# A change to a kernel

A Trainium2 kernel in raw Bass. Each change is traced through the code before it is run; then its result is given, and at the end why.

## The inputs

From the reference program:

~~~python
kernel_name = 'mk_macaron_d2_jaxref_r4_bed7a2'
~~~

The reference program's inputs, by name, type and shape:

~~~text
L0_attn_x: float32 [1, 4096, 256]
L0_attn_Wq: float32 [256, 256]
L0_attn_Wk: float32 [256, 256]
L0_attn_Wv: float32 [256, 256]
L0_attn_Wo: float32 [256, 256]
L0_attn_fmq_w: float32 [32, 32]
L0_attn_fmq_b: float32 [32]
L0_attn_fmk_w: float32 [32, 32]
L0_attn_fmk_b: float32 [32]
L0_attn_rms_w: float32 [32]
L0_ffn_router_w: float32 [8, 256]
L0_ffn_router_b: float32 [8]
L0_ffn_w_up: float32 [8, 512, 256]
L0_ffn_w_down: float32 [8, 256, 512]
L0_ffn_shared_w_up: float32 [1, 512, 256]
L0_ffn_shared_w_down: float32 [1, 256, 512]
L1_attn_Wqvk: float32 [256, 768]
L1_attn_Wo: float32 [256, 256]
L1_ffn_W_fc: float32 [1024, 256]
L1_ffn_W_proj: float32 [256, 1024]
~~~

## The kernel

This version passes the check below. Parts that the changes do not touch are left out, as marked.

~~~python
from contextlib import ExitStack
import concourse.bass as bass
from concourse import mybir
P = 128
D = 256
DC = D // P
EPS = 1e-5
F32 = mybir.dt.float32
F32R = mybir.dt.float32r
BF16 = mybir.dt.bfloat16
U32 = mybir.dt.uint32
ALU = mybir.AluOpType
ACT = mybir.ActivationFunctionType
AX_X = mybir.AxisListType.X
class Scope:
    def __init__(self, nc, ctx, stage):
        self.nc, self.ctx, self.stage = nc, ctx, stage
# ... lines 18 to 23 left out
    def sb(self, name, shape, dt=F32):
        return self.ctx.enter_context(self.nc.sbuf_tensor(f"{self.stage}_{name}", shape, dt))
    def ps(self, name, shape, dt=F32):
        return self.ctx.enter_context(self.nc.psum_tensor(f"{self.stage}_{name}", shape, dt))
    def sem(self, name):
        self.sems.append(self.nc.alloc_semaphore(name=f"{self.stage}_{name}"))
        return self.sems[-1]
BLOCK = 512
BLOCKS = 23
CONSTANTS = ("ident", "cols", "iota")
# ... lines 34 to 82 left out
def stage_norm(nc, core, stage, x1, x2, weights):
    T, x = core["T"], core["x"]
    RING = 4
    G = T // RING
    with ExitStack() as ctx:
        s = Scope(nc, ctx, stage)
# ... lines 89 to 96 left out
        def _(sp):
            for n, (dst, src, _, _) in enumerate(weights):
                sp.dma_start(dst[:, :], src).then_inc(weights_in[n], 16)
# ... lines 100 to 106 left out
        def tiles(eng, step):
            for k in range(RING):
                step(0, k, "first")
# ... lines 110 to 136 left out
        def _(pe):
            def transposes(t, k):
                pe.wait_ge(xn_ready, t + 1)
                for c in range(DC):
                    mm = pe.transpose(tr[k][:, c, :], xn[:, k, c * P:(c + 1) * P], core["ident"][:, :])
# ... lines 142 to 150 left out
def stage_route(nc, core, stage, x1, x2, xn, route, router, weights, load=None):
    T, x = core["T"], core["x"]
    RING = 4
    G = T // RING
    E = router["E"]
    with ExitStack() as ctx:
        s = Scope(nc, ctx, stage)
# ... lines 158 to 175 left out
        before = s.sb("before", [P, P])
# ... lines 177 to 179 left out
        slot = s.sb("slot", [P, 2, T])
        many = s.sb("many", [P, E, E])
        fills, base = s.sb("fills", [P, E]), s.sb("base", [P, E])
        ends = [s.sb(f"ends{k}", [P, 2 * E]) for k in range(2)]
# ... lines 184 to 201 left out
        def _(sp):
# ... lines 203 to 207 left out
            for n, (dst, src, _, _) in enumerate(weights):
                sp.dma_start(dst[:, :], src).then_inc(weights_in[n], 16)
# ... lines 210 to 216 left out
        def _(pool):
            for k in range(2):
                pool.memset(run[k][:, 0:T, :], 0.0).then_inc(cleared, 1)
                pool.memset(ends[k][:, 0:E], 0.0).then_inc(cleared, 1)
# ... lines 221 to 229 left out
        def _(dve):
# ... lines 231 to 291 left out
            dve.tensor_reduce(ends[0][:, E:2 * E], many[:, :, :], AX_X, ALU.add).then_inc(sstep, 1)
            n += 2
            for k, shift in enumerate((1, 2, 4)):
                a, b = ends[k % 2], ends[(k + 1) % 2]
# ... lines 296 to 299 left out
            dve.tensor_scalar(base[:, :], ends[1][:, E - 1:2 * E - 1], float(BLOCK), None, ALU.mult).then_inc(sstep, 1)
            dve.tensor_tensor(passed[:, :, :], iota[:, 0:BLOCKS].unsqueeze(2).broadcast_to([P, BLOCKS, E]),
                              ends[1][:, E:2 * E].unsqueeze(1).broadcast_to([P, BLOCKS, E]), ALU.is_ge).then_inc(sstep, 1)
# ... lines 303 to 311 left out
            for k in range(2):
                dve.tensor_reduce(slot[:, k, :], pick[:, k, :, :], AX_X, ALU.add).then_inc(sstep, 1)
            dve.tensor_copy(route["expert"][:, :], expert[:, 1, :]).then_inc(sstep, 1)
            dve.wait_ge(sstep, n + 10)
            dve.tensor_copy(route["slot"][:, :, :], slot[:, :, :]).then_inc(sstep, 1)
# ... lines 317 to 334 left out
        def _(pe):
            def transposes(t):
                pe.wait_ge(xn_ready, t + 1)
                for c in range(DC):
                    mm = pe.transpose(tr[t % RING][:, c, :], xn[:, t, c * P:(c + 1) * P], core["ident"][:, :])
# ... lines 340 to 347 left out
            def turn(n):
                for j in range(RING):
                    mm = pe.matmul(lgp[:, n * RING + j, :], lgT[:, j * P:(j + 1) * P], core["ident"][0:E, 0:E], start=True, stop=True)
                mm.then_inc(turned, 1)
# ... lines 352 to 356 left out
            for t in range(T):
# ... lines 358 to 360 left out
                if t % RING == RING - 1:
                    logits(t // RING)
                    if t >= RING:
                        pe.wait_ge(lgT_done, t // RING)
                        turn(t // RING - 1)
            pe.wait_ge(lgT_done, G)
            turn(G - 1)
# ... lines 368 to 374 left out
def stage_experts(nc, core, stage, x1, x2, xn, route, first_up, first_dn, up_dram, dn_dram, NE, gather):
    T, x = core["T"], core["x"]
    F = up_dram.shape[2] // DC
    FT = F // P
    TT = BLOCK // P
    G = T // TT
    N = BLOCK
    slots_x, slots_y = route["slots_x"], route["slots_y"]
    with ExitStack() as ctx:
        s = Scope(nc, ctx, stage)
# ... lines 385 to 431 left out
        def _(pool):
            for t in range(T):
                for k in range(2):
                    at = bass.IndirectOffsetOnAxis(ap=route["slot"][:, k, t:t + 1], axis=0)
                    pool.indirect_dma_start(slots_x[:, :], at, xn[:, t, :], None).then_inc(scattered, 16)
# ... lines 437 to 451 left out
            for t in range(T if gather else 0):
                if t >= RING:
                    pool.wait_ge(added, t - RING + 1)
                for k in range(2):
                    at = bass.IndirectOffsetOnAxis(ap=route["slot"][:, k, t:t + 1], axis=0)
                    pool.indirect_dma_start(y_in[t % RING][:, k, :], None, slots_y[:, :], at).then_inc(y_got[t % RING], 16)
        @block.tensor
        def _(pe):
            def ups(n, parts, first):
                for f in range(FT):
                    if not first:
# ... lines 463 to 475 left out
            def downs(n, first):
                for f in range(FT - 1):
                    pe.wait_ge(h_split, n * FT + f + 1)
                    for u in range(2):
                        if f == 0 and not first:
# ... lines 481 to 489 left out
            def transposes(j, k):
# ... lines 491 to 493 left out
                for c in range(DC):
                    for t in range(TT):
                        mm = pe.transpose(tr[c][:, t * P:(t + 1) * P], xr[k][:, t, c * P:(c + 1) * P], core["ident"][:, :])
                mm.then_inc(tr_done, 1)
            for g in range(G):
                at = slice(g * N, (g + 1) * N)
                v1, v2 = ([v[:, c, at] for c in range(DC)] for v in (x1, x2))
# ... lines 501 to 514 left out
        def _(act):
            def silus(n, first):
                for f in range(FT):
                    act.wait_ge(hp_ready, n * FT + f + 1)
                    if not first:
# ... lines 520 to 572 left out
def stage_spikes(nc, core, stage, x1, x2, fc, pj, out_dram=None):
    T, x = core["T"], core["x"]
    STEPS, BETA, THRESHOLD = 5, 0.9, 1.0
    F = fc[0].shape[1] // DC
    FT = F // P
    HT = 4
    TT = 4
    G = T // TT
    N = TT * P
    L = 2 + 3 * (STEPS - 1)
    with ExitStack() as ctx:
        s = Scope(nc, ctx, stage)
# ... lines 585 to 604 left out
        def _(pe):
            with pe.Fori(0, G) as g:
                for half in range(FT // HT):
                    for f in range(HT):
# ... lines 609 to 611 left out
                        for w, v in ((fc1, x1), (fc1, x2), (fc2, x1)):
                            for c in range(DC):
                                at = c * F + (half * HT + f) * P
                                mm = pe.matmul(hp[f][:, :], w[:, at:at + P], v[:, c, bass.ts(g, N)],
# ... lines 616 to 618 left out
                    for f in range(HT):
# ... lines 620 to 622 left out
                        at = (half * HT + f) * D
                        for t in range(TT):
                            for k, (a, b) in enumerate(((h1, pj1), (h1, pj2), (h2, pj1))):
                                mm = pe.matmul(yp[:, t, 0:D], a[:, f, t * P:(t + 1) * P], b[:, at:at + D],
# ... lines 627 to 630 left out
        def _(act):
            act.sem_inc(act_done, HT)
            act.sem_inc(relu_done, 2)
            act.sem_inc(y_ready, 1)
# ... lines 635 to 666 left out
        def _(dve):
            dve.sem_inc(h_split, HT)
            dve.sem_inc(h_used, HT)
            dve.sem_inc(y_free, 1)
            def first(g):
# ... lines 672 to 687 left out
            chain = [first]
            for k in range(1, STEPS):
                chain += [decay(y if k == 1 else mem), reset(y if k == 1 else mem), count]
            chain.append(add_to_x)
            def neuron_steps(g, todo):
# ... lines 693 to 696 left out
                if L - 1 in todo:
                    dve.wait_ge(neuron, g * L + L)
                    dve.sem_inc(y_free, 1)
            with dve.Fori(0, G) as i:
                neuron_steps(i, range(L))
def wait_if(eng, sem, value):
    if not isinstance(value, int) or value > 0:
        eng.wait_ge(sem, value)
def stage_linear_attention(nc, core, stage, ins, slots_y, slot, share):
# ... lines 706 to 709 left out
    with ExitStack() as ctx:
        s = Scope(nc, ctx, stage)
        RING, PART, AHEAD = 8, 4, 6
# ... lines 713 to 731 left out
        o, sq, on, oT = s.sb("o", [P, 2, D]), s.sb("sq", [P, 2, D]), s.sb("on", [P, 2, D]), s.sb("oT", [P, DC, P])
# ... lines 733 to 744 left out
        names = ("xn_ready", "tr_done", "xT_done", "q_ready", "k_ready", "v_ready", "q_done", "k_done", "v_done",
                 "kt_ready", "kt_done", "a_ready", "masked", "o_ready", "o_done", "sq_done", "S_done", "ss_done",
# ... lines 747 to 758 left out
        def _(sp):
            for dst, src in ((w_nat[0], ins["lwq"]), (w_nat[1], ins["lwk"]), (wv, ins["lwv"]), (wo_raw, ins["lwo"])):
                sp.dma_start(dst[:, :, :], src.rearrange("p (c n) -> p c n", c=DC)).then_inc(w_in, 16)
            for dst, src in ((b_raw[0], ins["lbq"]), (b_raw[1], ins["lbk"]), (rms, ins["lrms"]), (keep, ins["keep_kq"])):
                sp.dma_start(dst[:, :], src).then_inc(w_in, 16)
# ... lines 764 to 770 left out
        def _(pool):
            pool.memset(half_neg[:, :], -0.5).then_inc(half_set, 1)
            pool.wait_ge(half_set, 1)
            def gather(t):
                if t >= RING:
                    pool.wait_ge(added, t - RING + 1)
                for k in range(2):
                    at = bass.IndirectOffsetOnAxis(ap=slot[:, k, t:t + 1], axis=0)
                    pool.indirect_dma_start(y_in[t % RING][:, k, :], None, slots_y[:, :], at).then_inc(y_got[t % RING], 16)
            def part_rstd(q):
                at = slice(q * PART, (q + 1) * PART)
                pool.wait_ge(var_done, q + 1)
                pool.tensor_tensor(ln["rstd"][:, at], var[:, at], half_neg[:, 0:PART], ALU.pow).then_inc(rstd_done, 1)
# ... lines 784 to 795 left out
        def _(pe):
            pe.wait_ge(w_in, 16 * 8)
            pe.wait_ge(fm_in, 16 * 2 * 4)
            for n, dst in enumerate((qp, kp)):
                for c in range(DC):
                    for j in range(DC):
                        mm = pe.matmul(dst[:, c * DC + j, :], w_nat[n][:, j, c * P:(c + 1) * P], blocks[n][:, :],
# ... lines 803 to 805 left out
            def x_transposes(t, k):
                pe.wait_ge(m["xn_ready"], t + 1)
                wait_if(pe, m["v_done"], t)
                for c in range(DC):
                    mm = pe.transpose(trp[:, c, :], xn[:, k, c * P:(c + 1) * P], core["ident"][:, :])
                mm.then_inc(m["tr_done"], 1)
            def qk(t, k):
                pe.wait_ge(m["xT_done"], t + 1)
                for n, (dst, read, ready) in enumerate(((qp, "q_done", "q_ready"), (kp, "k_done", "k_ready"))):
                    wait_if(pe, m[read], t)
                    wf = w_feat[n][:, :, :, :, :].rearrange("p c h s e -> p c (h s e)")
                    for f in range(NP):
                        for c in range(DC):
                            mm = pe.matmul(dst[:, f, :], wf[:, c, f * P:(f + 1) * P], xT[:, k, c, :],
# ... lines 820 to 825 left out
            def k_transposes(t, k):
                pe.wait_ge(m["k_done"], t + 1)
                pe.wait_ge(m["S_done"], t * 2 + 2)
                for f in range(NP):
                    mm = pe.transpose(ktp[:, f, :], kf[:, k, f, :], core["ident"][:, :])
                mm.then_inc(m["kt_ready"], 1)
            def inside(t, k):
# ... lines 833 to 835 left out
                for f in range(NP):
                    for odd in range(2):
                        r = slice(DF * odd, DF * odd + DF)
                        mm = pe.matmul(ap[odd][:, f, :], kf[r, k, f, :], qf[r, k, f, :], start=True, stop=True)
                        if f == NP - 1:
                            mm.then_inc(m["a_ready"], 1)
# ... lines 842 to 857 left out
            def o_transposes(t, k):
                pe.wait_ge(m["on_done"], t + 1)
                wait_if(pe, m["x_done"], t)
                for c in range(DC):
                    mm = pe.transpose(oTp[:, c, :], on[:, k, c * P:(c + 1) * P], core["ident"][:, :])
# ... lines 863 to 872 left out
            def step(t, k, has_next, _):
                if has_next:
                    x_transposes(t + 1, 1 - k)
                inside(t, k)
                if has_next:
                    qk(t + 1, 1 - k)
                first = isinstance(t, int) and t == 0
                if not first:
                    o_transposes(t - 1, 1 - k)
                if has_next:
                    values(t + 1, 1 - k)
                outputs(t, k)
                if not first:
                    project(t - 1)
                if has_next:
# ... lines 888 to 892 left out
        def _(act):
# ... lines 894 to 919 left out
            def step(t, k, has_next, _):
                if has_next:
                    front(t + 1, 1 - k)
                o_out(t, k)
                if has_next:
# ... lines 925 to 927 left out
        def _(dve):
# ... lines 929 to 931 left out
            dve.sem_inc(m["S_done"], 1)
# ... lines 933 to 944 left out
            def part_var(q):
                at = slice(q * PART, (q + 1) * PART)
                mean_sum, mean_diff, dev_sum, diff_sq = (tmp[:, n, at] for n in range(4))
                dve.wait_ge(raw_done, (q + 1) * PART)
                dve.tensor_tensor(mean_sum, raw[:, at, 1], raw[:, at, 4], ALU.add).then_inc(ln_step, 1)
                dve.tensor_tensor(mean_diff, raw[:, at, 1], raw[:, at, 4], ALU.subtract).then_inc(ln_step, 1)
                dve.tensor_tensor(dev_sum, raw[:, at, 2], raw[:, at, 5], ALU.add).then_inc(ln_step, 1)
                dve.wait_ge(ln_step, 6 * q + 3)
                dve.tensor_scalar(ln["mean"][:, at], mean_sum, 0.5, None, ALU.mult).then_inc(ln_step, 1)
# ... lines 954 to 957 left out
                dve.tensor_tensor(var[:, at], dev_sum, diff_sq, ALU.add).then_inc(var_done, 1)
# ... lines 959 to 975 left out
            def mask(t, k):
                wait_if(dve, m["o_ready"], t - 1)
                for half in range(2):
                    dve.wait_ge(m["a_ready"], t * 2 + half + 1)
# ... lines 980 to 1005 left out
            def step(t, k, has_next, has_two):
                first = isinstance(t, int) and t == 0
# ... lines 1008 to 1010 left out
                if not first:
                    oT_out(t - 1)
                if has_next:
                    v_out(t + 1, 1 - k)
                add_S(t)
                if not first:
# ... lines 1017 to 1025 left out
def stage_softmax_attention(nc, core, stage, ins):
# ... lines 1027 to 1029 left out
    qk_parts = nc.dram_tensor(f"{stage}_qk_parts", (2, 2, H * HD, Tok), F32, kind="Internal").ap()
    with ExitStack() as ctx:
        s = Scope(nc, ctx, stage)
        o_all = s.sb("o_all", [P, T, H, HD])
        with ExitStack() as mid:
            sv = Scope(nc, mid, f"{stage}v")
            v = sv.sb("v", [P, T, H, HD])
            softmax_project(nc, core, f"{stage}p", ins, qk_parts, v, H, HD)
            softmax_heads(nc, core, f"{stage}h", ins, qk_parts, v, o_all, H, HD)
        softmax_output(nc, core, f"{stage}o", ins, o_all, H, HD)
def softmax_project(nc, core, stage, ins, qk_parts, v, H, HD):
    T, x = core["T"], core["x"]
    TT = 4
    G = T // TT
    N = TT * P
    with ExitStack() as ctx:
        s = Scope(nc, ctx, stage)
# ... lines 1047 to 1059 left out
        def groups(eng, step):
            step(0, 0, "first")
# ... lines 1062 to 1066 left out
        def _(sp):
            sp.dma_start(w[:, :, :], ins["swqvk"].rearrange("p (c n) -> p c n", c=DC)).then_inc(w_in, 16)
            with sp.Fori(0, G) as g:
                for j in range(4):
                    sp.wait_ge(m["part2"], g * 4 + (j + 1))
                    dst = qk_parts[j // 2, :, (j % 2) * P:(j % 2 + 1) * P, bass.ts(g, N)]
                    sp.dma_start(dst.rearrange("a p n -> p a n"), parts[j][:, :, :].bitcast(F32)).then_inc(stored[j], 16)
# ... lines 1074 to 1076 left out
        def _(pe):
            pe.wait_ge(w_in, 16)
            def transposes(t, k):
                pe.wait_ge(m["xn_ready"], t + 1)
                wait_if(pe, m["xT_done"], t - 1)
                for c in range(DC):
                    mm = pe.transpose(trp[k][:, c, :], xn[:, k, c * P:(c + 1) * P], core["ident"][:, :])
# ... lines 1084 to 1119 left out
                    wait_if(act, stored[j], g * 16)
                    act.activation(parts[j][:, 0, :], qp[j][:, :], ACT.Copy).then_inc(m["part1"], 1)
                    if position != "last":
                        xT_out(g * TT + (TT + j), j % 2, 1 - k, j)
            groups(act, step)
        @block.vector
        def _(dve):
            dve_stats(dve, x, T, ln)
            def normalise(t, k):
                wait_if(dve, m["tr_done"], t - 1)
                dve_normalise(dve, xn[:, k, :], x, ln, t).then_inc(m["xn_ready"], 1)
            for t in range(TT):
                normalise(t, t % 2)
            def step(g, k, position):
                if position != "last":
                    normalise(g * TT + TT, 0)
                for j in range(4):
                    n = g * 4 + j
                    dve.wait_ge(m["part1"], n + 1)
                    dve.tensor_tensor(parts[j][:, 1, :], qp[j][:, :], parts[j][:, 0, :].bitcast(F32),
                                      ALU.subtract).then_inc(m["part2"], 1)
                    if position != "last" and j < TT - 1:
                        normalise(g * TT + (TT + j + 1), (j + 1) % 2)
                for j in range(TT):
                    t = g * TT + j
                    dve.wait_ge(m["v_ready"], t + 1)
                    dve.tensor_copy(v[:, t, :, :], vp[j % 2][:, :, :]).then_inc(m["v_done"], 1)
            groups(dve, step)
def heads_plan(G, TG, LAG, LEAD):
    steps = [(g, kt) for g in range(G) for kt in range(TG * (g + 1))]
    NS, N = len(steps), TG * P
    tiles = [(t, c) for t in range(TG * G) for c in range(t // TG + 1)]
    ends = {g: max(i for i, s in enumerate(steps) if s[0] == g) for g in range(G)}
    full = 65 + 2 * N / 0.96
    def columns(g, kt):
        return N - max(0, kt - TG * g) * P
    def width(t, c):
        return min(N, (t + 1) * P - c * N)
    def reduce_cost(t, c):
        return 65 + 2 * width(t, c) / 0.96 + (320 if t % TG == TG - 1 and c == t // TG else 0)
    order = [(0, *i) for i in tiles[LEAD:]] + [(1, *i) for i in tiles[:LEAD]]
    total = sum(reduce_cost(t, c) for _, t, c in order)
    work = [330 + 204 + 330 * columns(*s) / N for s in steps]
# ... lines 1163 to 1169 stand in the diff
            cols = columns(g, kt)
            pe = max(pe, exp_end[-2])
            while True:
                started = slot_end[-2] <= pe
                late = n < NS and done < due[i] - 2 * full or i == NS - 1 and n < NS
                if late:
                    pe = max(pe, slot_end[-2])
# ... lines 1177 to 1186 stand in the diff
                    rel, t, c = order[n]
                    at[i].append((rel, "max", t, c))
# ... lines 1189 to 1196 stand in the diff
                slot_end.append(dve + 60)
            pe += 100 + 230 * cols / N + (110 if kt >= TG * g else 0)
            for h in range(2):
                act = max(act, pe + 200) + 55 + 0.86 * cols
                exp_end.append(act + 60)
            j = (i - LAG) % NS
            if (period or i >= LAG) and j in ends.values():
                act += 400
                outs.append((act + 300, period - (i < LAG), steps[j][0]))
            pe = max(pe, exp_end[-2 * LAG - 1]) + 107 + 427 * min(1, columns(*steps[j]) / (N // 2))
    return steps, [i[1:] for items in at for i in items if i[0] == 1], at, ends
def softmax_heads(nc, core, stage, ins, qk_parts, v, o_all, H, HD):
    T = core["T"]
    Tok = T * P
    PAIRS = H // 2
    TG = 4
    G = T // TG
    N = TG * P
    M = HD + 1
    KA, KS = 3 * HD, 3 * HD + 2
# ... lines 1217 to 1223 stand in the diff
    load_at = {6 + 10 * piece: piece for piece in range(PIECES)}
    def spans(step):
        g, kt = steps[step]
        lo = max(0, kt - TG * g) * P
        return [(qh, max(lo - qh * HN, 0)) for qh in range(2) if lo < (qh + 1) * HN]
    evict = {i: g for g, i in enumerate(group_end)}
    def ends_group(item):
        return item[1] == "max" and item[2] % TG == TG - 1 and item[3] == item[2] // TG
    DONE = (-1, "out", G - 1, 0)
    def takes(item):
        return 1
    def here(items, has_prev, has_next):
        return [i for i in items if (has_next or i[0] <= 0) and (has_prev or i[0] >= 0)]
    def ring(has_prev, has_next):
        place, n = {}, 0
        for items in at:
            for item in here(items, has_prev, has_next):
                place[item] = n
                n += takes(item) + (PAD if item == DONE else 0)
        return place, n
    PAD = 0
    PAD = -ring(True, True)[1] % A_RING
    places = {(hp, hn): ring(hp, hn)[0] for hp in (False, True) for hn in (False, True)}
    NPRO = sum(takes((0, *i)) for i in first)
    NB0, NB = ring(False, True)[1], ring(True, True)[1]
    def ring_base(pair):
        return NPRO if isinstance(pair, int) and pair == 0 else NPRO + (NB0 - NB) + pair * NB
    def ring_slot(pair, off):
        return (NPRO + off) % A_RING if isinstance(pair, int) and pair == 0 else (NPRO + NB0 + off) % A_RING
    def first_places():
        n = 0
        for item in first:
            yield n, item
            n += takes((0, *item))
    with ExitStack() as ctx:
        s = Scope(nc, ctx, stage)
        qs = [s.sb(f"qs{k}", [P, Tok], F32R) for k in range(2)]
        ks = [s.sb(f"ks{k}", [P, Tok], F32R) for k in range(2)]
        vh = [s.sb(f"vh{k}", [P, T, 2, M]) for k in range(2)]
        p = [s.sb(f"p{k}", [P, 2, N]) for k in range(P_RING)]
# ... lines 1264 to 1270 stand in the diff
        zero = s.sb("zero", [P, 1])
        op_sb = [s.sb(f"op_sb{k}", [P, HN]) for k in range(2)]
        og = [s.sb(f"og{k}", [P, TG, 2, M]) for k in range(2)]
        rden = [s.sb(f"rden{k}", [P, TG, 2, 1]) for k in range(2)]
        st = [s.ps(f"st{k}", [P, N]) for k in range(ST_RING)]
# ... lines 1276 to 1282 stand in the diff
        m = {n: s.sem(n) for n in names}
        block = ctx.enter_context(nc.Block())
        LOAD = 16 * 10 * PIECES
        LAST = ring_base(PAIRS - 1) + ring(True, False)[1]
        def pairs(eng, body):
            body(0, 0, 0, False, True)
            body(1, 1, 0, True, True)
            with eng.Fori(0, PAIRS // 2 - 2) as i:
                body(i * 2 + 2, 0, i + 1, True, True)
                body(i * 2 + 3, 1, i + 1, True, True)
            body(PAIRS - 2, 0, PAIRS // 2 - 1, True, True)
            body(PAIRS - 1, 1, PAIRS // 2 - 1, True, False)
        def low(g, kt):
            return max(0, kt - TG * g) * P
        @block.sync
        def _(sp):
            for n, name in enumerate(("hide_kq2", "hide_qk2", "ident2")):
                sp.dma_start(mask_raw[:, n, :, :], ins[name]).then_inc(mask_in, 16)
            def load(pair, k, piece):
                cols = slice(piece * N, (piece + 1) * N)
                for h in range(2):
                    rows = bass.ds((pair * 2 + h) * HD, HD)
                    b = 64 * h
                    for n, part in enumerate((0, 0, 1)):
                        sp.dma_start(qs[k][b + n * HD:b + (n + 1) * HD, cols].bitcast(F32), qk_parts[0, part, rows, cols]).then_inc(qk_in[k], 16)
# ... lines 1308 to 1325 stand in the diff
                        sp.wait_ge(m["s_ready"], pair * (2 * NS) + 2 * i)
# ... lines 1327 to 1334 stand in the diff
        def _(pool):
            for k in range(2):
                for h in range(2):
                    b = 64 * h + 2 * HD
                    pool.memset(ks[k][b:b + 32, :].bitcast(F32), 1.0).then_inc(ones_set, 1)
                    pool.wait_ge(ones_set, 2 * k + h + 1)
                pool.memset(vh[k][:, :, :, HD:M], 1.0).then_inc(m["vh_ready"], 1)
                pool.wait_ge(m["vh_ready"], k + 1)
            pool.memset(zeros[:, :], 0.0).then_inc(const_done, 1)
            pool.memset(zero[:, :], 0.0).then_inc(zero_set, 1)
            pool.wait_ge(zero_set, 1)
            def take_v(pair, k):
                if not (isinstance(pair, int) and pair < 2):
                    pool.wait_ge(m["pv_done"], pair * NS - NS)
                pool.tensor_tensor(vh[k][:, :, :, 0:HD], v[:, :, bass.ds(pair * 2, 2), :],
                                   zero[:, :].unsqueeze(2).unsqueeze(3).broadcast_to([P, T, 2, HD]), ALU.add).then_inc(m["vh_ready"], 1)
            def maxima_parts(pair, g):
                n = pair * G + g
                k = g % 2
                pool.wait_ge(m["neg_done"], n + 1)
                wait_if(pool, m_in, n * 32 - 32)
                pool.tensor_tensor(neg_parts[k][:, :, 0, :], neg[k][:, :, :],
                                   zero[:, :].unsqueeze(2).broadcast_to([P, 2, TG]), ALU.add).then_inc(m["part1_done"], 1)
                pool.wait_ge(m["part1_done"], n + 1)
                pool.tensor_tensor(neg_parts[k][:, :, 1, :], neg[k][:, :, :], neg_parts[k][:, :, 0, :].bitcast(F32),
                                   ALU.subtract).then_inc(m["parts_done"], 1)
            def normalise(pair, g, place):
                n = pair * G + g
                k = g % 2
                pool.wait_ge(m["a_free"], place + 1 + A_RING)
                pool.wait_ge(m["rden_done"], n + 1)
                pool.tensor_tensor(o_all[:, g * TG:(g + 1) * TG, bass.ds(pair * 2, 2), :], og[k][:, :, :, 0:HD],
                                   rden[k][:, :, :, :].broadcast_to([P, TG, 2, HD]), ALU.mult).then_inc(m["norm_done"], 1)
            pool.sem_inc(m["parts_done"], 2)
            pool.sem_inc(m["norm_done"], 2)
            take_v(0, 0)
            for n, item in first_places():
                if ends_group((0, *item)):
                    maxima_parts(0, item[1] // TG)
            def body(pair, k, half, has_prev, has_next):
                for i, items in enumerate(at):
                    for item in here(items, has_prev, has_next):
                        rel, kind, a, b = item
                        if ends_group(item):
                            maxima_parts(pair + rel, b)
                        if kind == "out":
                            normalise(pair + rel, a, ring_base(pair) + places[has_prev, has_next][item])
                    if has_next and i == group_end[3]:
                        take_v(pair + 1, 1 - k)
            pairs(pool, body)
            normalise(PAIRS - 1, G - 1, LAST)
        @block.tensor
        def _(pe):
            def product_a(pair, k, t, c, slot, h):
                width = min(N, (t + 1) * P - c * N)
                b = 64 * h
                return pe.matmul(ap[slot][:, h, 0:width], qs[k][b:b + KA, t * P:(t + 1) * P],
                                 ks[k][b:b + KA, c * N:c * N + width], start=True, stop=c != t // TG)
            def mask_a(t, c, slot):
                width = (t + 1) * P - c * N
                for half in range(2):
                    for h in range(2):
                        b = 64 * h
                        mm = pe.matmul(ap[slot][:, h, width - P:width], ident[b:b + 64, half, :],
                                       hide_qk[b:b + 64, half, :], start=False, stop=(half == 1))
                return mm
            def pass_a(pair, k, t, c, place, slot):
                pe.wait_ge(m["a_free"], place + 1)
                for h in range(2):
                    mm = product_a(pair, k, t, c, slot, h)
# ... lines 1405 to 1415 stand in the diff
                for j in range(2):
                    mm = pe.transpose(ap[slot][:, 0, j * P:(j + 1) * P], op_sb[g % 2][:, j * P:(j + 1) * P], core["ident"][:, :])
                mm.then_inc(m["a_ready"], count)
            def item_of(pair, k, item, place, slot):
# ... lines 1420 to 1427 stand in the diff
                g, kt = steps[i]
                lo = low(g, kt)
                diagonal = kt >= TG * g
                bank = [st[(2 * i + h) % ST_RING] for h in range(2)]
                if beside:
                    (rel, _, t, c), place, slot = beside
                    ka = (1 - k) if rel else k
                if kt == 0:
                    pe.wait_ge(m_in, pair * (32 * G) + 32 * (g + 1))
                for h in range(2):
                    b = 64 * h
                    pe.wait_ge(m["exp_done"], pair * (2 * NS) + 2 * i + 1 + h)
                    mm = pe.matmul(bank[h][:, lo:N], ks[k][b:b + KS, kt * P:(kt + 1) * P],
                                   qs[k][b:b + KS, g * N + lo:(g + 1) * N], start=True, stop=not diagonal)
                    if not diagonal:
                        mm.then_inc(m["s_ready"], 1)
                    if beside:
                        if h == 0:
                            pe.wait_ge(m["a_free"], place + 1)
                        mm_a = product_a(pair + rel, ka, t, c, slot, 1 - h)
                if diagonal:
                    for half in range(2):
                        for h in range(2):
                            b = 64 * h
                            mm = pe.matmul(bank[h][:, lo:lo + P], ident[b:b + 64, half, :], hide_kq[b:b + 64, half, :],
                                           start=False, stop=(half == 1))
                            if half == 1:
                                mm.then_inc(m["s_ready"], 1)
                if beside:
                    if c == t // TG:
                        mm_a = mask_a(t, c, slot)
                    mm_a.then_inc(m["a_ready"], 1)
            def values(pair, k, i):
                g, kt = steps[i]
                n = pair * G + g
                if i == 0:
                    pe.wait_ge(m["vh_ready"], pair + 3)
                if kt == 0:
                    wait_if(pe, m["op_out"], n)
                pe.wait_ge(m["exp_done"], pair * (2 * NS) + 2 * i + 5)
                for qh, lo in spans(i):
                    for h in range(2):
                        strip = 32 * (2 * h + qh)
                        mm = pe.matmul(op[strip:strip + M, lo:HN], vh[k][:, kt, h, :],
# ... lines 1472 to 1477 left out
            for n, item in first_places():
                item_of(0, 0, (0, *item), n, n % A_RING)
            def body(pair, k, half, has_prev, has_next):
                entered = False
                for i in range(NS):
                    items = here(at[i], has_prev, has_next)
                    if not entered and any(item[0] > 0 for item in items):
                        entered = True
                        pe.wait_ge(qk_in[1 - k], (half + 1 + k) * LOAD)
                    placed = [(item, ring_base(pair) + places[has_prev, has_next][item],
                               ring_slot(pair, places[has_prev, has_next][item])) for item in items]
                    paired = placed[:1] if items and items[0][1] == "max" else []
                    scores(pair, k, i, paired[0] if paired else None)
                    for item, place, slot in placed[len(paired):]:
                        item_of(pair, k, item, place, slot)
                    j = i - LAG
                    if j >= 0:
                        values(pair, k, j)
                    elif has_prev:
                        values(pair - 1, 1 - k, NS + j)
            pairs(pe, body)
            for j in range(NS - LAG, NS):
                values(PAIRS - 1, 1, j)
            gather(PAIRS - 1, G - 1, LAST, LAST % A_RING, 1)
        @block.scalar
        def _(act):
            act.wait_ge(mask_in, 48)
            for n, dst in enumerate((hide_kq, hide_qk, ident)):
                act.activation(dst[:, :, :], mask_raw[:, n, :, :], ACT.Copy).then_inc(const_done, 1)
            act.sem_inc(m["exp_done"], 3)
            act.wait_ge(m["op_zeroed"], 1)
            def exps(pair, k, i):
                g, kt = steps[i]
                lo = low(g, kt)
                act.wait_ge(m["s_ready"], pair * (2 * NS) + 2 * i + 1)
                wait_if(act, m["pv_done"], pair * NS + i + 1 - P_RING)
                for h in range(2):
                    if h:
                        act.wait_ge(m["s_ready"], pair * (2 * NS) + 2 * i + 2)
                    act.activation(p[i % P_RING][:, h, lo:N], st[(2 * i + h) % ST_RING][:, lo:N], ACT.Exp,
                                   scale=SCALE).then_inc(m["exp_done"], 1)
            def op_copy(pair, i, base, out):
                g = evict[i]
                act.wait_ge(m["pv_done"], pair * NS + i + 1)
                if g >= 2:
                    wait_if(act, m["a_ready"], base + out[0, "out", g - 2, 0] + 1)
                elif not (isinstance(pair, int) and pair == 0):
                    act.wait_ge(m["a_ready"], prev_out(pair, g))
                act.activation(op_sb[g % 2][:, :], op[:, :], ACT.Copy).then_inc(m["op_out"], 1)
            def prev_out(pair, g):
                if g == 1:
                    return ring_base(pair) + places[True, True][DONE] + 1
                first_pair = isinstance(pair, int) and pair == 1
                return ring_base(pair - 1) + places[not first_pair, True][0, "out", G - 2, 0] + 1
            def body(pair, k, half, has_prev, has_next):
                for i in range(NS):
                    exps(pair, k, i)
                    j = i - LAG
                    if j in evict:
                        op_copy(pair, j, ring_base(pair), places[has_prev, has_next])
                    elif has_prev and NS + j in evict:
                        first_pair = isinstance(pair, int) and pair == 1
                        op_copy(pair - 1, NS + j, ring_base(pair - 1), places[not first_pair, True])
            pairs(act, body)
            for j in range(NS - LAG, NS):
                if j in evict:
                    op_copy(PAIRS - 1, j, ring_base(PAIRS - 1), places[True, False])
        @block.vector
        def _(dve):
            dve.sem_inc(m["a_free"], A_RING)
            def reduce(pair, t, c, place, slot):
                width = min(N, (t + 1) * P - c * N)
                g = t // TG
                dve.wait_ge(m["a_ready"], place + 1)
                dve.reduce_max(top[g % 2][:, :, t % TG, c:c + 1], ap[slot][:, :, 0:width], AX_X).then_inc(m["a_free"], 1)
                if t % TG == TG - 1 and c == g:
                    dve.wait_ge(m["a_free"], place + 1 + A_RING)
# ... lines 1555 to 1564 stand in the diff
                def by_tile(tile):
                    return tile[:, :, :, :].rearrange("p (q j) h e -> p j h q e", j=2)
                dve.wait_ge(m["a_ready"], place + 1)
                dve.wait_ge(m["norm_done"], n + 1)
                dve.reciprocal(by_tile(rden[g % 2]), src[:, :, :, :, HD:M]).then_inc(m["rden_done"], 1)
                dve.tensor_copy(by_tile(og[g % 2]), src[:, :, :, :, 0:M]).then_inc(m["a_free"], count)
            def item_of(pair, item, place, slot):
# ... lines 1572 to 1579 stand in the diff
                item_of(0, (0, *item), n, n % A_RING)
            def body(pair, k, half, has_prev, has_next):
                for items in at:
                    for item in here(items, has_prev, has_next):
                        off = places[has_prev, has_next][item]
                        item_of(pair, item, ring_base(pair) + off, ring_slot(pair, off))
            pairs(dve, body)
            take_out(PAIRS - 1, G - 1, LAST, LAST % A_RING, 1)
def softmax_output(nc, core, stage, ins, o_all, H, HD):
    T, x = core["T"], core["x"]
    with ExitStack() as ctx:
        s = Scope(nc, ctx, stage)
        wo = s.sb("wo", [P, DC, D])
        oT = s.sb("oT", [P, 4, DC, P])
        trp = [s.ps(f"trp{k}", [P, DC, P]) for k in range(4)]
        yp = [s.ps(f"yp{k}", [P, D]) for k in range(4)]
        w_in = s.sem("w_in")
        m = {n: s.sem(n) for n in ("tr_done", "oT_done", "y_ready", "x_done")}
        block = ctx.enter_context(nc.Block())
        @block.sync
        def _(sp):
            sp.dma_start(wo[:, :, :], ins["swo"].rearrange("p (c n) -> p c n", c=DC)).then_inc(w_in, 16)
        @block.tensor
        def _(pe):
            def transposes(t):
                wait_if(pe, m["oT_done"], t - 3)
                for c in range(DC):
                    o = o_all[:, t, c * (H // 2):(c + 1) * (H // 2), :].rearrange("p h e -> p (h e)")
                    mm = pe.transpose(trp[t % 4][:, c, :], o, core["ident"][:, :])
                mm.then_inc(m["tr_done"], 1)
            transposes(0)
            transposes(1)
            pe.wait_ge(w_in, 16)
            for t in range(T):
                if t + 2 < T:
                    transposes(t + 2)
                pe.wait_ge(m["oT_done"], t + 1)
                wait_if(pe, m["x_done"], t - 3)
                for c in range(DC):
                    mm = pe.matmul(yp[t % 4][:, :], oT[:, t % 4, c, :], wo[:, c, :], start=(c == 0), stop=(c == DC - 1))
                mm.then_inc(m["y_ready"], 1)
        @block.scalar
        def _(act):
            for t in range(T):
# ... lines 1624 to 1632 left out
def build(nc, ins, out_dram):
    Tok = ins["x"].shape[0]
    T = Tok // P
    with ExitStack() as ctx:
        s = Scope(nc, ctx, "core")
        NE = ins["up"].shape[0]
        core = dict(T=T, x=s.sb("x", [P, T, D]), ident=s.sb("ident", [P, P]), cols=s.sb("cols", [P, 4]),
                    iota=s.sb("iota", [P, 32]))
        slot, share = s.sb("slot", [P, 2, T], U32), s.sb("share", [P, 2, T])
        slots_x, slots_y = (nc.dram_tensor(n, (BLOCKS * BLOCK, D), F32, kind="Internal").ap() for n in ("slots_x", "slots_y"))
        for n, kind in enumerate(STAGES):
            if kind in ("moe", "spike"):
                with ExitStack() as parts:
                    sp = Scope(nc, parts, f"{kind}{n}")
                    x1 = sp.sb("xT1", [P, DC, Tok], F32R)
                    x2 = sp.sb("xT2", [P, DC, Tok], F32R)
                    first, second = (ins["up"][NE - 1], ins["dn"][NE - 1]) if kind == "moe" else (ins["fc"], ins["proj"])
                    weights = []
                    for j, src in enumerate((first, second)):
                        shape = list(src.shape)
                        weights.append((sp.sb(f"raw{j}", shape), src, sp.sb(f"first{j}", shape, F32R),
                                        sp.sb(f"second{j}", shape, F32R)))
                    if kind == "moe":
                        xn = sp.sb("xn", [P, T, D])
                        route = dict(slot=slot, share=share,
# ... lines 1658 to 1666 left out
            if kind == "lin":
                stage_linear_attention(nc, core, f"lin{n}", ins, slots_y, slot, share)
            if kind == "soft":
                stage_softmax_attention(nc, core, f"soft{n}", ins)
def kernel(**inputs):
# ... lines 1672 to 1692 left out
    arrays = {
# ... lines 1694 to 1698 left out
        "ident": np.eye(P, dtype=np.float32),
# ... lines 1700 to 1723 left out
    for name, v in arrays.items():
        ins[name] = nc.dram_tensor(f"in_{name}", v.shape, mybir.dt.from_np(v.dtype), kind="ExternalInput").ap()
    out = nc.dram_tensor("out_0", (x.shape[0] * x.shape[1], D), F32, kind="ExternalOutput").ap()
# ... lines 1727 to 1729 left out
~~~

## The check

Each version is built for the chip and then run in the instruction-level simulator with its race detector on. The run must end, and the outputs must be finite and agree with the reference within bounds. A version can fail by a data race, a semaphore race, a deadlock, NaN or inf, wrong values, a read of memory that it has not written, or a refusal by the build. The simulator fills memory that was never written with NaN and refuses most reads of bytes that still belong to an earlier tile. The race detector takes semaphore waits and drains, with what follows from them, as order. Queue order serves between TensorE's matmuls and transposes, except in the row-tile case below; on another engine it does not order a compute instruction's write after an earlier compute instruction's read, whatever the distance. It also counts as data races, when nothing orders them, two engines on one PSUM bank and 32-partition quadrant, reads included; two matmuls from different row tiles of one tiling mode into one bank and quadrant; and two Pool instructions in which different Q7 cores both read or both write the same 16 partitions, the cores being counted from each operand's start partition. A wait on an engine's compute instruction covers its earlier compute instructions. Most reads of SBUF or PSUM bytes last written under another tensor's name are refused, padding included.

## Change 1, to the kernel above

~~~diff
--- before.py
+++ after.py
@@ -1163,7 +1163,7 @@
     due = [sum(work[:i + 1]) / sum(work) * total for i in range(NS)]
     pe = act = dve = 0
     exp_end, slot_end, seen = [0] * 4, [0, 0], [0] * NS
-    turns, outs, values_end = [], [], {}
+    outs = []
     for period in range(4):
         at, done, n = [[] for _ in steps], 0, 0
         for i, (g, kt) in enumerate(steps):
@@ -1177,10 +1177,7 @@
                     started = True
                 if not started:
                     break
-                if turns and turns[0][0] <= pe and not late:
-                    at[i].append((turns[0][1] - period, "turn", turns.pop(0)[2], 0))
-                    pe, cost = pe + 150, 300
-                elif outs and outs[0][0] <= pe and not late:
+                if outs and outs[0][0] <= pe and not late:
                     at[i].append((outs[0][1] - period, "out", outs.pop(0)[2], 0))
                     pe, cost = pe + 350, 480
                 elif n < NS and done < due[i] + full:
@@ -1189,8 +1186,6 @@
                     cost = reduce_cost(t, c)
                     pe += 100 + 220 * width(t, c) / N + (110 if c == t // TG else 0)
                     n, done = n + 1, done + cost
-                    if cost > full:
-                        turns.append((max(dve, pe + 200) + cost + 1000, period + rel, t // TG))
                 else:
                     break
                 dve = max(dve, pe + 200) + cost
@@ -1217,7 +1212,7 @@
     SCALE = float(D) ** -0.5
     P_RING, ST_RING, A_RING, LAG = 4, 3, 2, 2
     HN = N // 2
-    steps, first, at, ends = heads_plan(G, TG, LAG, 10 * TG)
+    steps, first, at, ends = heads_plan(G, TG, LAG, 11 * TG)
     NS = len(steps)
     group_end = [ends[g] for g in range(G)]
     PIECES = G
@@ -1264,7 +1259,7 @@
         top = [s.sb(f"top{k}", [P, 2, TG, G]) for k in range(2)]
         neg = [s.sb(f"neg{k}", [P, 2, TG]) for k in range(2)]
         neg_parts = [s.sb(f"neg_parts{k}", [P, 2, 2, TG], F32R) for k in range(2)]
-        neg_rows = [s.sb(f"neg_rows{k}", [4 * TG, P], F32R) for k in range(2)]
+        neg_rows = nc.dram_tensor(f"{stage}_neg_rows", (2, 4 * TG, P), F32, kind="Internal").ap()
         mask_raw = s.sb("mask_raw", [P, 3, 2, P])
         hide_kq, hide_qk, ident = (s.sb(n, [P, 2, P], BF16) for n in ("hide_kq", "hide_qk", "identb"))
         zeros = s.sb("zeros", [P, N], BF16)
@@ -1276,7 +1271,7 @@
         ap = [s.ps(f"ap{k}", [P, 2, N]) for k in range(A_RING)]
         op = s.ps("op", [P, HN])
         mask_in, const_done, ones_set, m_in = (s.sem(n) for n in ("mask_in", "const_done", "ones_set", "m_in"))
-        zero_set = s.sem("zero_set")
+        zero_set, rows_in, rows_seen = s.sem("zero_set"), s.sem("rows_in"), s.sem("rows_seen")
         qk_in = [s.sem(f"qk_in{k}") for k in range(2)]
         names = ("a_ready", "a_free", "neg_done", "part1_done", "parts_done", "s_ready", "exp_done",
                  "pv_done", "op_out", "vh_ready", "rden_done", "norm_done", "op_zeroed")
@@ -1308,18 +1303,25 @@
                     src = qk_parts[1, 0:2, rows, cols]
                     sp.dma_start(ks[k][b:b + 2 * HD, cols].bitcast(F32), src).then_inc(qk_in[k], 16)
                     sp.dma_start(ks[k][b + 2 * HD:b + 3 * HD, cols].bitcast(F32), qk_parts[1, 0, rows, cols]).then_inc(qk_in[k], 16)
-            def maxima(pair, k, g, place):
-                sp.wait_ge(m["a_free"], place + 1 + A_RING)
+            def maxima(pair, k, g):
+                n = pair * G + g
+                wait_if(sp, m_in, n * 32)
+                sp.sem_inc(rows_seen, 1)
+                sp.wait_ge(m["parts_done"], n + 3)
+                sp.dma_start(neg_rows[g % 2].rearrange("r p -> p r"),
+                             neg_parts[g % 2][:, :, :, :].rearrange("p h a t -> p (h a t)").bitcast(F32),
+                             allow_slow_non_contiguous=True).then_inc(rows_in, 16)
+                sp.wait_ge(rows_in, pair * (16 * G) + 16 * (g + 1))
                 for h in range(2):
                     dst = qs[k][64 * h + KA:64 * h + KS, g * N:(g + 1) * N]
-                    sp.dma_start(dst.bitcast(F32).rearrange("a (t p) -> a t p", p=P),
-                                 neg_rows[g % 2][2 * TG * h:2 * TG * (h + 1), :].bitcast(F32)).then_inc(m_in, 16)
+                    sp.dma_start(dst.bitcast(F32), neg_rows[g % 2, 2 * TG * h:2 * TG * (h + 1), :]
+                                 .rearrange("(a t) p -> a (t p)", a=2)).then_inc(m_in, 16)
             sp.wait_ge(ones_set, 4)
             for piece in range(PIECES):
                 load(0, 0, piece)
             for n, item in first_places():
-                if item[0] == "turn":
-                    maxima(0, 0, item[1], n)
+                if ends_group((0, *item)):
+                    maxima(0, 0, item[1] // TG)
             def body(pair, k, half, has_prev, has_next):
                 for i, items in enumerate(at):
                     if has_next and i in load_at:
@@ -1327,8 +1329,8 @@
                         load(pair + 1, 1 - k, load_at[i])
                     for item in here(items, has_prev, has_next):
                         rel, kind, a, b = item
-                        if kind == "turn":
-                            maxima(pair + rel, (1 - k) if rel else k, a, ring_base(pair) + places[has_prev, has_next][item])
+                        if ends_group(item):
+                            maxima(pair + rel, (1 - k) if rel else k, b)
             pairs(sp, body)
             sp.wait_ge(m_in, 32 * G * PAIRS)
         @block.gpsimd
@@ -1405,11 +1407,6 @@
                 if c == t // TG:
                     mm = mask_a(t, c, slot)
                 mm.then_inc(m["a_ready"], 1)
-            def turn(pair, g, place, slot):
-                pe.wait_ge(m["a_free"], place + 1)
-                pe.wait_ge(m["parts_done"], pair * G + g + 3)
-                pe.transpose(ap[slot][0:4 * TG, 0, 0:P], neg_parts[g % 2][:, :, :, :].rearrange("p h a t -> p (h a t)").bitcast(F32),
-                             core["ident"][:, :]).then_inc(m["a_ready"], 1)
             def gather(pair, g, place, slot, count):
                 pe.wait_ge(m["a_free"], place + 1)
                 pe.wait_ge(m["op_out"], pair * G + g + 1)
@@ -1420,8 +1417,6 @@
                 rel, kind, a, b = item
                 if kind == "max":
                     pass_a(pair + rel, (1 - k) if rel else k, a, b, place, slot)
-                elif kind == "turn":
-                    turn(pair + rel, a, place, slot)
                 else:
                     gather(pair + rel, a, place, slot, 1 + (PAD if item == DONE else 0))
             def scores(pair, k, i, beside):
@@ -1555,10 +1550,6 @@
                     dve.wait_ge(m["parts_done"], pair * G + g + 1)
                     dve.tensor_reduce(neg[g % 2][:, :, :], top[g % 2][:, :, :, 0:g + 1], AX_X, ALU.max,
                                       negate=True).then_inc(m["neg_done"], 1)
-            def rows_out(pair, g, place, slot):
-                dve.wait_ge(m["a_ready"], place + 1)
-                wait_if(dve, m_in, pair * (32 * G) + 32 * g)
-                dve.tensor_copy(neg_rows[g % 2][:, :], ap[slot][0:4 * TG, 0, 0:P]).then_inc(m["a_free"], 1)
             def take_out(pair, g, place, slot, count):
                 n = pair * G + g
                 src = ap[slot][:, 0, 0:2 * P].rearrange("p (j h q e) -> p j h q e", j=2, h=2, q=2)
@@ -1572,8 +1563,6 @@
                 rel, kind, a, b = item
                 if kind == "max":
                     reduce(pair + rel, a, b, place, slot)
-                elif kind == "turn":
-                    rows_out(pair + rel, a, place, slot)
                 else:
                     take_out(pair + rel, a, place, slot, 1 + (PAD if item == DONE else 0))
             for n, item in first_places():
~~~

### Trace

1. Hunks in order.
- `heads_plan`: the "turn" items go; only "max" and "out" remain.
- LEAD: `10 * TG` becomes `11 * TG`, so 40 becomes 44.
- `neg_rows`: two SBUF [16, 128] F32R tiles become one DRAM tensor (2, 16, 128) F32.
- Semaphores: `rows_in` and `rows_seen` are added.
- SP `maxima`: waits `m_in`, increments `rows_seen`, waits `parts_done`, stores `neg_parts` transposed to DRAM, waits `rows_in`, then loads two qs row pairs. Its triggers move from "turn" items to `ends_group` items.
- PE `turn`, DVE `rows_out` and their dispatch go.

2. Sizes. `shift in (1, 2, 4)` suggests E = 8, and BLOCKS = 23 fits 2·Tok/512 + 7 at Tok = 4096: T = 32, G = 8. 3·HD + 2 must fit a 64-row half, and D = 256 gives HD = 16, H = 16, PAIRS = 8, KA = 48, KS = 50. NS = 4·(1+…+8) = 144 steps, and also 144 tiles. These are inferred, but `group_end[3]` and the two-pair edges of `pairs` agree. SBUF falls by 1024 bytes per partition; no space question arises.

3. Does `heads_plan` still use a removed name? The printed body uses `outs`, `order`, `slot_end` and `exp_end`; `turns` and `values_end` were used only in deleted lines. `first` keeps rel 1 items. An out gets `period - (i < LAG)` and so becomes rel 0 or −1 when popped. `first` holds 44 maxima, NPRO = 44.

4. Ring parity. `ring(True, True)` counts 144 maxima plus 8 outs = 152, so PAD = 0 with A_RING = 2. NB is even, so `(NPRO + NB0 + off) % A_RING` holds for every pair from 1, and `ring_base(1)` = 44 + NB0. PE, DVE, Pool and ACT all derive places from the same `places`, so removing the turns removes one `a_ready` and one `a_free` increment together. DONE, `(-1, "out", 7, 0)`, is created at i = 1 (j = 143) of the next period, hence rel −1. Group 6 ends at step 111, its out is created at i = 113 and has about 30 steps left in the period. The keys that `op_copy` and `prev_out` look up therefore remain. An out is appended after its step's item loop, so PE gathers no earlier than i + 1, when `op_copy` can already have run.

5. LEAD = 44 cuts group 4: groups end at tiles 4, 12, 24, 40, 60, 84, 112, 144, so (16,0)…(16,3) run ahead and (16,4) starts the next body. Could DVE overwrite `top[0]` for group 4 while group 2's `tensor_reduce` reads it? Between them lies group 3's end, with `dve.wait_ge(m["a_free"], place + 1 + A_RING)`, a wait on its own reduce, which is later than group 2's reduction and covers it. From pair to pair, group 7's end stands between group 6 and the next group 0. The columns 0:5 of all four t are written before the read at (19,4). Closed.

6. Does every score step find its maxima already issued? Score groups 4, 5, 6, 7 begin at steps 40, 60, 84, 112. Their last tiles are order items 16, 40, 68, 100. Items are paced by cost against `due`, roughly one per step, and `late` forces laggards. Margins are about 24, 20, 16, 12 steps. Groups 0 to 3 finish in the preceding body, or in the prologue, since `i == NS - 1 and n < NS` forces the remainder. So PE issues the pass before `pe.wait_ge(m_in, pair * (32 * G) + 32 * (g + 1))`.

7. Is there a circular wait through SP? Loads stand at i = 6, 16, …, 76 and wait `s_ready` for 2i, steps already issued by PE. Rel 1 items come after about item 100, later than step 76, so the `qk_in` that PE awaits does not stand behind a rel 1 `maxima` on SP. A `maxima` at step i needs the pass at step i, DVE's reduce and Pool's parts. Pool for group n needs `m_in` of n − 2, an earlier SP job. DVE for n needs parts of n − 2. Every edge goes to an earlier step or group; no cycle is found.

8. Semaphore values in `maxima`. n = 0: `wait_if` skips, `parts_done` ≥ 3 (two seed increments plus one), `rows_in` ≥ 16. n = 1: `m_in` ≥ 32, `parts_done` ≥ 4, `rows_in` ≥ 32. n = 36: 1152, 39, 592. n = 63: 2016, 66, 1024. SP order is n order. Can different increments meet a wait? Only one `rows_in` DMA is in flight, and its full 16 is awaited. The two `m_in` DMAs of a group share the semaphore, but every wait is a multiple of 32 and the next group starts only after `wait_if(sp, m_in, n * 32)`. That replaces the gate DVE's `rows_out` supplied. The DMA page of the Trainium skill warns about two in-flight DMAs sharing a semaphore; here only the sum of both is ever awaited. `rows_seen` has no printed waiter.

9. Hazards on `neg_parts`. RAW: the store waits `parts_done` n + 3, incremented by the instruction that writes part 1, and Pool waited `part1_done` before it. WAR: Pool's next write into the same k is group n + 2, which waits `m_in` ≥ 32(n + 1). Those loads were issued after SP's `rows_in` wait for n, so the store's read precedes by transitivity. `neg` is rewritten after `parts_done` of n − 2, as before; the removed PE reader left no other wait behind.

10. Hazards on the DRAM rows. The store into `neg_rows[g % 2]` follows `m_in` ≥ 32n, so group n − 2's loads have finished reading it. The loads follow full `rows_in`; the Trainium skill's DMA page says a dependent DMA needs the first one's completion semaphore and not the queue, and that wait is present. All 16×128 elements of the half are written before being read. G is even, so parity alternates across pairs too.

11. Hazard on qs. The load writes rows 48:50 (and 112:114) of `qs[1 - k]` for the next pair, last read by the previous pair's scores. The old path passed through PE's `turn`. Does an order remain? The group's last pass was issued on PE after all those scores; its `a_ready` leads to DVE's reduce, `neg_done`, Pool and `parts_done`, which SP awaits. That chain covers the earlier score matmuls. `product_a` reads rows 0:48 (and 64:112) only, so concurrent passes touch other partitions.

12. Layout and values. Free index r = h·8 + a·4 + t. The store writes DRAM row r, column p. The load takes rows 8h…8h+7 as `(a t) p -> a (t p)`, giving [2, 512] into the [2, 512] qs slice: entry (a, t·128 + p), matching query order. The bitcasts keep F32 on both sides, so no cast is asked of SP. The values were already rounded to F32R by Pool, so the old transpose and copy and this copy agree.

13. Legality. SBUF source [128, 16], dim 0 is partitions; DRAM destination steps [1, 128]. One descriptor per element gives 2048, 128 per engine plus the completion, well under 65,535. The 4-byte strided rows are slow, not wrong. `allow_slow_non_contiguous=True` is the flag for that strided last dim; how the builder treats it is not printed. The DRAM name carries the stage, like `qk_parts`.

14. Weighing. No fault is found on the printed lines. The riskiest new access is the reload of `neg_rows` into qs: `sp.wait_ge(rows_in, ...)` closes its read, and the `a_ready` to `parts_done` chain closes its overwrite. Residual risks are the builder's handling of the strided store and the approximate schedule in step 6. The forecast is a pass.

Verdict before the run: it passes the check (chance of passing: 82 in 100).

### Result

The version passed the check. It also gave the right result on a Trainium2 chip.

## Why change 1 passed

A near version failed with a semaphore race:

~~~text
SemaphoreRace: SP (I-15481) waits for semaphore $103 soft4h_m_in >= 32, which can be met by SP (I-15473) (incremented it to 16), SP (I-15474) (incremented it to 32) and also by SP (I-15478) (incremented it to 48), SP (I-15479) (incremented it to 64): on hardware the wait may pass after either.
~~~

From that version to this one:

~~~diff
--- before.py
+++ after.py
@@ -1272,5 +1272,5 @@
         op = s.ps("op", [P, HN])
         mask_in, const_done, ones_set, m_in = (s.sem(n) for n in ("mask_in", "const_done", "ones_set", "m_in"))
-        zero_set, rows_in = s.sem("zero_set"), s.sem("rows_in")
+        zero_set, rows_in, rows_seen = s.sem("zero_set"), s.sem("rows_in"), s.sem("rows_seen")
         qk_in = [s.sem(f"qk_in{k}") for k in range(2)]
         names = ("a_ready", "a_free", "neg_done", "part1_done", "parts_done", "s_ready", "exp_done",
@@ -1306,5 +1306,6 @@
             def maxima(pair, k, g):
                 n = pair * G + g
-                wait_if(sp, m_in, n * 32 - 32)
+                wait_if(sp, m_in, n * 32)
+                sp.sem_inc(rows_seen, 1)
                 sp.wait_ge(m["parts_done"], n + 3)
                 sp.dma_start(neg_rows[g % 2].rearrange("r p -> p r"),
~~~

The place most easily broken is `m_in`. Every group's two qs loads add 16 each to it, and `maxima` issues them from SP as before, but the DVE copy that gated them is gone.

A wait for 32 means "group 0 landed" only if group 1's loads cannot add to the count first. `wait_if(sp, m_in, n * 32)` ensures this: before group 1, SP waits for 32, and before group 2 for 64. So at most one group's pair is in flight, and every wait on `m_in` is a whole multiple of 32.

The near version had `wait_if(sp, m_in, n * 32 - 32)`. Group 1 then skipped the wait, and its loads (likely I-15478 and I-15479) could run beside group 0's (likely I-15473 and I-15474). Group 2's wait for 32, likely I-15481, could be met by either pair, as the message says.

The deciding rule comes from the message. The Trainium skill's DMA page states the same hazard for two in-flight DMAs sharing one semaphore. Before the change, `rows_out` on DVE held the equivalent gate, `pair * (32 * G) + 32 * g`, which is 32n.

`sp.sem_inc(rows_seen, 1)` has no printed waiter. No run with the stricter wait alone is shown here, so its share is open.

The trace in hindsight. The forecast was right. Step 8 decided it: it ran the `m_in` counts 0, 32, 1152 and 2016, and named `wait_if(sp, m_in, n * 32)` as what keeps one group in flight.

Step 2 inferred T, HD and G from partly left-out code, and step 6's pacing of roughly one item per step was an estimate. Step 13 left the builder's handling of the strided store open; the build accepted it. The passing run and the right chip result also settle the step 6 doubt for this schedule. The purpose of `rows_seen` stays open.

To carry over. When a change removes another engine's step that gated loads sharing one counting semaphore, check that each group's loads wait for the full count of every earlier group, not one group less, or come after every wait that does not count them.
